# A change to a kernel

A Trainium2 kernel in raw Bass. Each change is traced through the code before it is run; then its result is given, and at the end why.

## The inputs

From the reference program:

~~~python
kernel_name = 'mk_xattn_ffn_d4_seqx_r8_2ee006'
~~~

The reference program's inputs, by name, type and shape:

~~~text
x: float32 [16, 128, 128]
ctx_1024: float32 [16, 128, 128]
pos_1xS2: int32 [1, 128]
mask_BxS2_bf1: bool [16, 128]
L0_xattn_Wq: float32 [128, 512]
L0_xattn_Wk: float32 [128, 512]
L0_xattn_Wv: float32 [128, 512]
L0_xattn_Wo: float32 [512, 128]
L0_xattn_bo: float32 [128]
L0_ffn_positions: int32 [128]
L0_ffn_theta: float32 [32]
L0_ffn_gamma1: float32 [128]
L0_ffn_gamma2: float32 [128]
L0_ffn_q_w: float32 [128, 1024]
L0_ffn_q_b: float32 [1024]
L0_ffn_k_w: float32 [128, 1024]
L0_ffn_k_b: float32 [1024]
L0_ffn_v_w: float32 [128, 1024]
L0_ffn_v_b: float32 [1024]
L0_ffn_o_w: float32 [1024, 128]
L0_ffn_o_b: float32 [128]
L0_ffn_router_w: float32 [128, 31]
L0_ffn_router_b: float32 [31]
L0_ffn_sh_w1: float32 [128, 128]
L0_ffn_sh_b1: float32 [128]
L0_ffn_sh_w2: float32 [128, 128]
L0_ffn_sh_b2: float32 [128]
L0_ffn_re_w1: float32 [31, 128, 128]
L0_ffn_re_b1: float32 [31, 128]
L0_ffn_re_w2: float32 [31, 128, 128]
L0_ffn_re_b2: float32 [31, 128]
L1_xattn_Wq: float32 [128, 128]
L1_xattn_Wk: float32 [128, 128]
L1_xattn_Wv: float32 [128, 128]
L1_xattn_Wo: float32 [128, 128]
L1_xattn_bo: float32 [128]
L1_xattn_g1: float32 [128]
L1_xattn_b1: float32 [128]
L1_xattn_g2: float32 [128]
L1_xattn_b2: float32 [128]
L1_ffn_ln1_w: float32 [128]
L1_ffn_ln2_w: float32 [128]
L1_ffn_wqkv: float32 [192, 128]
L1_ffn_wo: float32 [128, 128]
L1_ffn_gate_w: float32 [8, 128]
L1_ffn_w13: float32 [8, 512, 128]
L1_ffn_w2: float32 [8, 128, 256]
L2_xattn_W: float32 [128, 256]
L2_xattn_b: float32 [128]
L2_ffn_gate_w: bfloat16 [32, 128]
L2_ffn_bias: float32 [32]
L2_ffn_W1: bfloat16 [32, 128, 64]
L2_ffn_W3: bfloat16 [32, 128, 64]
L2_ffn_W2: bfloat16 [32, 64, 128]
L2_ffn_sw1: bfloat16 [64, 128]
L2_ffn_sw3: bfloat16 [64, 128]
L2_ffn_sw2: bfloat16 [128, 64]
L3_ffn_w_gate: float32 [384, 128]
L3_ffn_w_up: float32 [384, 128]
L3_ffn_w_down: float32 [128, 384]
~~~

## The kernel

This version passes the check below. Parts that the changes do not touch are left out, as marked.

~~~python
from contextlib import ExitStack
import math
import concourse.bass as bass
from concourse import mybir
from concourse.alu_op_type import AluOpType as ALU
ACT = mybir.ActivationFunctionType
AX_X = mybir.AxisListType.X
F32 = mybir.dt.float32
BF16 = mybir.dt.bfloat16
F32R = mybir.dt.float32r
I32 = mybir.dt.int32
U32 = mybir.dt.uint32
U8 = mybir.dt.uint8
I16 = mybir.dt.int16
P = 128
B = 16
BANK = 512
PAIRS = B // 2
HEADS = 4
EPS = 1e-5
NEG = -1e30
NONE = -3e38
GONE = -3.2e38
HIDDEN_ORDER = [0, 2, 4, 1, 3, 5]
MAGIC = 1.5 * 2.0 ** 23
QMAX = 32767.0
LAYERS = [
    dict(name="l0x", units=2, heads=8, dim=64, front=4),
    dict(name="l0f", units=4, heads=16, dim=64, front=7),
    dict(name="l1x", units=4, heads=16, dim=8, front=4),
    dict(name="l1f", units=4, heads=16, dim=8, front=3),
]
JOIN = {"l0x": 17, "l1x": 16}
AWAY = {"before": -2, "last": -1, "own": 0, "next": 1, "after": 2}
ORDER = {
    "l0x": dict(
        PE=[("S", 0, "own"), ("F", 0, "next"), ("OP", 0, "before"), ("F", 2, "next"), ("T", 0, "last"), ("F", 1, "next"),
            ("T", 1, "last"), ("F", 3, "next"), ("V", 0, "last")],
        ACT=[("F", 0, "next"), ("E", 0, "own"), ("F", 2, "next"), ("E", 1, "own"), ("F", 1, "next"), ("O", 0, "last"),
             ("F", 3, "next")],
        DVE=[("M", 0, "own"), ("M", 1, "own"), ("CS", 0, "next"), ("OP", 0, "before"), ("C", 0, "last"), ("N", 0, "own"),
             ("C", 1, "last"), ("N", 1, "own"), ("Y", 0, "after")],
        POOL=[]),
    "l0f": dict(
        PE=[("S", 0, "own"), ("V", 1, "last"), ("F", 3, "next"), ("F", 4, "next"), ("OP", 0, "last"), ("T", 0, "own"),
            ("F", 5, "next"), ("T", 1, "own"), ("F", 6, "next"), ("F", 0, "after"), ("V", 0, "own"), ("T", 2, "own"),
            ("F", 1, "after"), ("T", 3, "own"), ("F", 2, "after")],
        ACT=[("E", 0, "own"), ("O", 1, "last"), ("E", 1, "own"), ("E", 2, "own"), ("E", 3, "own"), ("F", 5, "next"),
             ("F", 6, "next"), ("F", 0, "after"), ("O", 0, "own"), ("C", 2, "own"), ("C", 3, "own")],
        DVE=[("M", 0, "own"), ("M", 1, "own"), ("M", 2, "own"), ("F", 3, "next"), ("R", 0, "own"), ("M", 3, "own"),
             ("R", 1, "own"), ("Y", 0, "after"), ("F", 4, "next"), ("C", 0, "own"), ("R", 2, "own"), ("OP", 0, "last"),
             ("C", 1, "own"), ("R", 3, "own"), ("F", 1, "after"), ("CX", 0, "own"), ("F", 2, "after")],
        POOL=[("N", 0, "own"), ("N", 1, "own"), ("N", 2, "own"), ("N", 3, "own"), ("F", 4, "next"), ("Y", 0, "after"),
              ("F", 2, "after")]),
    "l1x": dict(
# ... lines 56 to 73 stand in the diff
EXPERTS = [
    dict(name="l0m", steps=32, group=4, halves=1, gated=False, up=P, wcols=2 * P + 1, gates=32, front=5),
    dict(name="l1m", steps=8, group=2, halves=2, gated=True, up=4 * P, wcols=6 * P, gates=8, front=5),
    dict(name="l2m", steps=17, group=4, halves=1, gated=True, up=2 * P, wcols=3 * P, gates=32, front=8),
]
AHEAD = {"l0m": 3, "l1m": 4, "l2m": 4}
UP_AHEAD = 3
BEHIND = {"l0m": 1, "l1m": 2, "l2m": 2}
NORMS = {"l0x": ["r1"], "l0f": ["r12"], "l0m": ["rms"], "ctx": ["r1"], "l1x": ["r12"], "l1f": ["r12", "r1"],
         "l1m": ["rms"], "l2x": ["r1"], "l2m": ["r1"], "l3x": ["r1"], "l3m": ["r1"]}
PARTS = {n: {"l0x": [(0, 4), (4, B)], "l1x": [(0, 4), (4, B)], "l2x": [(0, 8), (8, B)], "l2m": [(0, 8), (8, B)],
             "l3x": [(4 * g, 4 * g + 4) for g in range(4)], "l3m": [(0, 8), (8, 14), (14, B)], "ctx": [(0, B)]}.get(n, [(0, 12), (12, B)]) for n in NORMS}
AFTER = {"l0x": "l0f", "l0f": "l0m", "l0m": "l1x", "l1x": "l1f", "l1f": "l1m", "l1m": "l2x", "l2m": "l3x", "l3x": "l3m"}
CHUNKS = B * P // BANK
GCOLS = 33
CAPACITY = 2 * 512 * 4 // 32
def build(nc, a, out):
    ctx = ExitStack()
    with ctx:
        def sb(name, shape, dt=F32):
            return ctx.enter_context(nc.sbuf_tensor(name, shape, dt))
        def sem(name):
            return ctx.enter_context(nc.semaphore(name))
        def pair(name):
            return [sem(f"{name}{s}") for s in range(2)]
        def bank(name):
            return ctx.enter_context(nc.psum_tensor(name, [P, BANK], F32))
        def wide(ap, n, m):
            return ap.unsqueeze(2).to_broadcast([P, n, m])
        def over(ap, n):
            return ap.unsqueeze(1).to_broadcast([P, n, ap.shape[1]])
        def split(ap, n):
            return ap.rearrange("p (n m) -> p n m", n=n)
        score_bank = [bank(f"score_bank{s}") for s in range(4)]
        turn_bank, out_bank = bank("turn_bank"), bank("out_bank")
        f_bank = [bank(f"f_bank{s}") for s in range(2)]
        s_bank, t_bank, v_bank = score_bank[0:2], score_bank[2:4], [turn_bank, out_bank]
        router_bank = s_bank[0]
        l2x_bank = score_bank
        sum_bank = f_bank + v_bank
        hid_bank = score_bank[1:4] + score_bank[0:1]
        X = sb("X", [P, B, P])
        AO = sb("AO", [P, B, P])
        Y = sb("Y", [P, B, P])
        YT = sb("YT", [P, B * P])
        CTX = sb("CTX", [P, B, P])
        with nc.sbuf_tensor("parts", [P, 6 * 8 * P], F32R) as parts:
            pass
# ... lines 122 to 159 left out
        CF = sb("CF", [P, a["cf"].shape[1]])
# ... lines 161 to 172 left out
        spread_o = W0X[:, 0, :]
# ... lines 174 to 224 left out
        before = CF[:, P:2 * P]
# ... lines 226 to 241 left out
        bo = {"l0x": BROW[:, 0:P], "l0f": BROW[:, P:2 * P], "l1x": BROW[:, 2 * P:3 * P], "l2x": BROW[:, 3 * P:4 * P]}
# ... lines 243 to 278 left out
        y_ready, aux_ready, cT_ready = pair("y_ready"), sem("aux_ready"), pair("cT_ready")
        f_full, f_drained = pair("f_full"), pair("f_drained")
        turned, regrouped, o_ready = sem("turned"), sem("regrouped"), sem("o_ready")
        oT_ready, copied_by = sem("oT_ready"), {"DVE": sem("copied_dve"), "ACT": sem("copied_act")}
        skip_ready = sem("skip_ready")
        scored, maxed, exped, normed = sem("scored"), sem("maxed"), sem("exped"), sem("normed")
        flipped, copied, weighed, gathered = sem("flipped"), sem("copied"), sem("weighed"), sem("gathered")
# ... lines 286 to 312 left out
        front_at, n = {}, 0
        for name, uses in [("l0x", 4 * B), ("l0f", 7 * B), ("l0m", 6), ("l1x", 4 * B), ("l1f", 3 * B),
                           ("l1m", 6), ("l2x", 4), ("l2m", 4), ("turn_w3", 3), ("routed3", 2)]:
            front_at[name] = n
            n += uses
        for j, L in enumerate(LAYERS):
            L["no"] = j
        unit_at = {"l0x": 0, "l0f": 2 * B, "l1x": 6 * B, "l1f": 10 * B}
        batch_at = {"l0x": 0, "l0f": B, "l1x": 2 * B, "l1f": 3 * B}
        recips_at = {"l1x": 0, "l1f": PAIRS}
        hid_at, set_at, stage_no, nh, ns = {}, {}, {}, 0, 0
        for j, M in enumerate(EXPERTS):
# ... lines 325 to 329 left out
        def place(at, per, i, s, c):
            c = at + per * s + c
            return c % 2, per * i + c // 2 + 1
        def front_use(name, c):
            c += front_at[name]
            return c % 2, c // 2 + 1
        def unit_no(L, i, s, u):
            return unit_at[L["name"]] + L["units"] * s + u + 2 * L["units"] * i
        def batch_no(L, i, s):
            return batch_at[L["name"]] + s + 2 * i
        def narrow_no(L, i, s):
            return batch_no(L, i, s) - 2 * B
        def unit_slot(L, u, s):
            return u if L["units"] == 4 else 2 * (s % 2) + u
        copies, copies_at, nc_ = {}, {}, {"DVE": 0, "ACT": 0}
        for name in ("l1x", "l1f"):
            for by in nc_:
                copies[name, by] = [u for what, u, _ in ORDER[name][by] if what == "C"]
                copies_at[name, by] = nc_[by]
                nc_[by] += B * len(copies[name, by])
        def copy_of(L, i, s, u):
            by = "DVE" if u in copies[L["name"], "DVE"] else "ACT"
# ... lines 352 to 430 left out
        def _(sp):
# ... lines 432 to 476 left out
            for b in range(2, B):
                for job in (2, 3):
                    r, k = place(front_at["l0x"], 4, b // 2 - 1, b % 2, job)
# ... lines 480 to 496 left out
            def expert_loads(M, first, beside=None, between=None):
# ... lines 498 to 529 left out
                r, k = front_use(n, M["front"])
# ... lines 531 to 577 left out
        def _(pool):
# ... lines 579 to 586 left out
            for ring in (exped, flipped, copied, weighed, roped):
                pool.sem_inc(ring, 4)
            for ring in (summed, added, regrouped, o_ready):
                pool.sem_inc(ring, 1)
            link(pool.memset(half_neg[:, :], -0.5))
            def power(name, only=None):
                for part, (lo, hi) in enumerate(PARTS[name]):
                    if only not in (None, part):
                        continue
                    if name == "l0x":
                        pool.wait_ge(rooted, 1)
                    pool.wait_ge(varied, part_at[name] + part + 1)
                    for what in NORMS[name]:
                        src, dst = (ve12, r12) if what == "r12" else (cve, cr1) if name == "ctx" else (ve, r1)
                        last = pool.tensor_tensor(dst[:, lo:hi], src[:, lo:hi], half_neg[:, lo:hi], ALU.pow)
                    if name == "l3x" or name == "l3m" and hi < B or name in ("l2x", "l2m") and part == 0:
                        link(last)
                        link(pool.tensor_tensor(less_mean[:, lo:hi], mean[:, lo:hi], r1[:, lo:hi], ALU.mult))
                        last = pool.tensor_scalar(shift[:, lo:hi], less_mean[:, lo:hi], -1.0, None, ALU.mult)
                    last.then_inc(rooted, 1)
            def attention(L):
                n = L["name"]
                def do(what, u, i, s):
                    t = s % 2
                    if n == "l0f" and what == "Y":
                        b = 2 * i + s
                        pool.wait_ge(y_ready[t], PAIRS * L["no"] + s // 2 + 1 + i)
                        pool.tensor_tensor(y_aux[t][:, :], y_tok[t][:, :], gamma1_row, ALU.mult).then_inc(aux_ready, 1)
                        pool.wait_ge(aux_ready, s + 1 + 2 * i)
                        pool.tensor_tensor(tile(AO, b), y_aux[t][:, :], CROW[:, :], ALU.add).then_inc(skip_ready, 1)
                    if what == "N":
                        c = unit_slot(L, u, s)
                        pool.wait_ge(rec_ready, unit_no(L, i, s, u) + 1)
                        probs4 = split(held[c][:, :], HEADS)
                        pool.tensor_tensor(probs4, probs4, wide(prob_rec[c][:, :], HEADS, P), ALU.mult).then_inc(normed, 1)
                    if n == "l0f" and what == "F" and u in (2, 4):
                        z, dst = u // 2 - 1, (qT, kT)[u // 2 - 1][t]
                        if isinstance(i, int) and 2 * i + s < 2:
                            pool.wait_ge(scored, unit_no(LAYERS[0], PAIRS - 1, s, 0) + LAYERS[0]["units"])
                        else:
                            pool.wait_ge(scored, unit_no(L, i, s, 0) - L["units"])
                        r, k = place(front_at[n], L["front"], i, s, u)
                        pool.wait_ge(f_drained[r], k + 1)
                        pool.tensor_tensor(dst[:, 0:BANK], rope_a[z][:, :], rope_c[z][:, :], ALU.subtract).then_inc(roped, 1)
                        pool.tensor_tensor(dst[:, BANK:2 * BANK], rope_b[z][:, :], rope_d[z][:, :], ALU.add).then_inc(roped, 1)
                    if L["dim"] == 8 and what == "Y":
                        b = 2 * i + s
                        if isinstance(b, int) and b in ((0, 2) if n == "l1x" else (0,)):
                            power(n, b // 2)
                            pool.wait_ge(rooted, part_at[n] + b // 2 + 1)
                        if isinstance(b, int) and b < 2:
                            if n == "l1f":
                                r, k = place(front_at["l1x"], L["front"], PAIRS - 1, s, 0)
                                pool.wait_ge(f_drained[r], k + 1)
                        else:
                            r, k = place(front_at[n], L["front"], i - 1, s, 0)
                            pool.wait_ge(f_drained[r], k + 1)
                        def across(ap):
                            return col(ap, b).to_broadcast([P, P])
                        if n == "l1x":
                            pool.tensor_tensor(y_tok[t][:, :], tile(X, b), across(mean), ALU.subtract)
                        last = pool.tensor_tensor(y_aux[t][:, :], tile(CTX if n == "l1x" else X, b),
                                                  across(cmean if n == "l1x" else mean), ALU.subtract)
                        last.then_inc(aux_ready, 1)
                        pool.wait_ge(aux_ready, batch_no(L, i, s) - B + 1)
                        if n == "l1x":
                            if not (isinstance(i, int) and 2 * i + s < 2):
                                pool.wait_ge(scored, unit_no(L, i, s, 0) - L["units"])
                            pool.tensor_tensor(mask_row[t], tile(MASK, b), ones_bf[:, :], ALU.mult)
                            pool.tensor_tensor(y_tok[t][:, :], y_tok[t][:, :], across(r12), ALU.mult)
                            pool.tensor_tensor(y_aux[t][:, :], y_aux[t][:, :], across(cr1), ALU.mult)
                            last = pool.tensor_tensor(tile(AO, b), tile(X, b), BOX1[:, :], ALU.add)
                        else:
                            pool.tensor_tensor(y_tok[t][:, :], y_aux[t][:, :], across(r12), ALU.mult)
                            last = pool.tensor_tensor(tile(AO, b), y_aux[t][:, :], across(r1), ALU.mult)
                        last.then_inc(y_ready[t], 1)
                return do
            def tokens_split(name):
                pool.wait_ge(y_split, CHUNKS * stage_no[name] + CHUNKS)
            def residual(name, groups=range(CHUNKS)):
                for g in groups:
                    four = slice(4 * g, 4 * g + 4)
                    if name == "l0m":
                        link(pool.tensor_tensor(Y[:, four, :], Y[:, four, :], over(gamma2_row, 4), ALU.mult))
                    link(pool.tensor_tensor(X[:, four, :], X[:, four, :], AO[:, four, :], ALU.add))
                    if name == "l0m":
                        link(pool.tensor_tensor(X[:, four, :], X[:, four, :], Y[:, four, :], ALU.add))
                    if g == CHUNKS - 1:
                        pool.sem_inc(step(name + ".x_ready"), 1)
            def gate(M, i, s, c, h):
                n, q, at = M["name"], step_no(M, i, s, c, h), (c * M["halves"] + h) % 4
                if n == "l1m" and set_is(M, i, s, 1) and c == h == 0:
                    pool.wait_ge(gated, CHUNKS * M["halves"])
                pool.wait_ge(acted, q + 1)
                if c % 2 == 0 and h == 0:
                    pool.wait_ge(gate_loaded[s % 2][c // 2], 16 * gate_loads(M, i, s))
                pool.tensor_tensor(act_sb[at][:, :], gate_rows[n][s % 2][:, BANK * c:BANK * c + BANK], act_sb[at][:, :], ALU.mult)\
                    .then_inc(gated, 1)
            def rest_of_weights(M, i, s, lo, hi):
                at = set_at["l1m"] + s + M["group"] * i
                if lo == 0:
                    if set_is(M, i, s, 1):
                        pool.wait_ge(w_split, at)
                    pool.wait_ge(w_high_made, at + 1)
                return pool.tensor_tensor(weights_part("l1m", s, 1, lo, hi), wslot(M, s)[:, lo:hi], weights_part("l1m", s, 0, lo, hi),
# ... lines 692 to 739 left out
            pool.tensor_copy(before_bf[:, :], before)
# ... lines 741 to 751 left out
            two_layers(pool, "POOL", "l0x", attention(LAYERS[0]), "l0f", attention(LAYERS[1]), ahead={("l0f", 2): behind_first})
# ... lines 753 to 787 left out
            last.then_inc(step("l1x.weights"), 1)
# ... lines 789 to 812 left out
            two_layers(pool, "POOL", "l1x", attention(LAYERS[2]), "l1f", attention(LAYERS[3]),
# ... lines 814 to 817 left out
            tokens_split("l1m")
            rest_of_weights(EXPERTS[1], 0, 1, 0, BANK)
            rest_of_weights(EXPERTS[1], 0, 1, BANK, BANK + 2 * P).then_inc(w_split, 1)
            residual("l1m")
            r, k = front_use("l0m", 4)
            pool.wait_ge(f_drained[r], k + 1)
            pool.tensor_tensor(AO[0:B, :, :], batch_rows[:, :].unsqueeze(1).to_broadcast([B, B, P]),
                               ident[0:B, 0:B].unsqueeze(2).to_broadcast([B, B, P]), ALU.mult).then_inc(step("l2x.spread"), 1)
            def gate_l1m(i, s, c, h):
                M = EXPERTS[1]
                if set_is(M, i, s, 0):
                    return
                gate(M, i, s, c, h)
                after_it = later(M, i, s, c, h, CHUNKS * M["halves"])
                if after_it and (c, h) == (2, 0):
                    rest_of_weights(M, after_it[0], after_it[1], 0, BANK)
                if after_it and (c, h) == (2, 1):
                    rest_of_weights(M, after_it[0], after_it[1], BANK, BANK + 2 * P).then_inc(w_split, 1)
            def gate_l2m(i, s, c, h):
                if not set_is(EXPERTS[2], i, s, 0):
                    gate(EXPERTS[2], i, s, c, h)
            sets(pool, EXPERTS[1], gate_l1m)
            power("l2x")
            power("l2m")
            sets(pool, EXPERTS[2], gate_l2m)
            power("l3x")
            power("l3m")
            for n, at in enumerate((2, 1, 3, 4)):
                pool.wait_ge(step("l3m.part_max"), n + 2)
                pool.partition_all_reduce(quant[:, at, 1:2], quant[:, at, 0:1], P, bass.bass_isa.ReduceOp.max)\
                    .then_inc(step("l3m.all_max"), 1)
        @block.scalar
        def _(act):
            def attention(L):
                n, units = L["name"], L["units"]
                def unit_step(what, u, i, s):
                    k = unit_no(L, i, s, u)
                    c = unit_slot(L, u, s)
                    if what == "E":
                        act.wait_ge(maxed, k + 1)
                        act.wait_ge(flipped, k + 1)
                        for m in range(HEADS):
                            sums = dict(accum_out=prob_sum[c][:, m:m + 1]) if L["dim"] == 64 else {}
                            last = act.activation(held[c][:, P * m:P * m + P], score_bank[c][:, P * m:P * m + P], ACT.Exp,
                                                  bias=top_score[c][:, m:m + 1], **sums)
                        last.then_inc(exped, 1)
                    if what == "C":
                        act.wait_ge(flipped, k + 5)
# ... lines 866 to 875 stand in the diff
                    if what == "O":
                        act.wait_ge(weighed, unit_no(L, i, s, 2 * u) + 6)
                        if u == 0:
                            act.wait_ge(summed, batch_no(L, i, s) + 1)
                        blocks = split(oT[:, 0:BANK], 4) if n == "l0x" else oT[:, :].rearrange("p (g two t) -> p two g t", two=2, t=P)[:, u]
                        act.activation(blocks, split(out_bank[:, :], 4), ACT.Copy).then_inc(gathered, 1)
                def do(what, u, i, s):
                    t = s % 2
                    if what != "F":
                        unit_step(what, u, i, s)
                        return
                    r, k = place(front_at[n], L["front"], i, s, u)
                    bk = f_bank[r]
                    if u == 0:
                        act.wait_ge(f_full[r], k + 1)
                        if n == "l1x":
                            act.activation(yT[t][:, :], bk[:, 0:P], ACT.Identity, scale=vec["l1x_g1"], bias=vec["l1x_b1"])
                            act.activation(cT[t][:, :], bk[:, P:2 * P], ACT.Identity, scale=vec["l1x_g2"],
                                           bias=vec["l1x_b2"]).then_inc(f_drained[r], 1)
                        elif n == "l1f":
                            act.activation(yT[t][:, :], bk[:, 0:P], ACT.Copy, scale=vec["l1f_ln1"]).then_inc(f_drained[r], 1)
                        elif n == "l0f":
                            act.activation(yT1[t][0:P - 1, :], bk[0:P - 1, 0:P], ACT.Copy).then_inc(f_drained[r], 1)
                        else:
                            act.activation(yT[t][:, :], bk[:, 0:P], ACT.Copy).then_inc(f_drained[r], 1)
                    if n == "l0x" and u in (1, 2):
                        act.wait_ge(f_full[r], k + 1)
                        act.activation((qT if u == 1 else kT)[t][:, 0:BANK], bk[:, :], ACT.Copy,
                                       scale=64 ** -0.5 if u == 1 else 1.0).then_inc(f_drained[r], 1)
                    if n == "l0x" and u == 3:
                        act.wait_ge(f_full[r], k + 1)
                        act.wait_ge(weighed, unit_no(L, i, s, 0) + 2)
                        act.activation(V64[t][:, 0:8, :], split(bk[:, :], 8), ACT.Copy).then_inc(f_drained[r], 1)
                    if n == "l0f" and u >= 5:
                        h0 = 8 * (u - 5)
                        if isinstance(i, int) and 2 * i + s < 2:
                            act.wait_ge(weighed, unit_no(LAYERS[0], PAIRS - 1, s, 0) + LAYERS[0]["units"] + 4)
                        else:
                            act.wait_ge(weighed, unit_no(L, i, s, 0))
                        act.wait_ge(f_full[r], k + 1)
                        act.activation(V64[t][:, h0:h0 + 8, :], split(bk[:, :], 8), ACT.Copy).then_inc(f_drained[r], 1)
                    if n == "l1x" and u == 1:
                        act.wait_ge(f_full[r], k + 1)
                        act.activation(qT[t][:, 0:P], bk[:, 0:P], ACT.Copy, scale=8 ** -0.5).then_inc(f_drained[r], 1)
                    if n == "l1x" and u == 3:
                        act.wait_ge(f_full[r], k + 1)
                        act.wait_ge(weighed, unit_no(L, i, s, 0))
                        act.activation(V8[t][:, :, 0:8], split(bk[:, 0:P], 16), ACT.Copy).then_inc(f_drained[r], 1)
                return do
            def turned_stream(n, **how):
                for g in range(4):
                    r, k = front_use(n, g)
                    act.wait_ge(f_full[r], k + 1)
                    act.activation(YT[:, BANK * g:BANK * g + BANK], f_bank[r][:, :], ACT.Copy, **how).then_inc(f_drained[r], 1)
            def experts(M):
                n, H = M["name"], M["halves"]
                def step_of(i, s, c, h):
# ... lines 933 to 941 left out
                    if set_is(M, i, s, 0) and c * H + h == 1:
                        r, k = front_use(n, M["front"])
                        act.wait_ge(f_full[r], k + 1)
                        act.activation(GT[n][:, :], f_bank[r][:, :], ACT.Copy).then_inc(f_drained[r], 1)
# ... lines 946 to 951 left out
                def round_step(i, s, c, h):
# ... lines 953 to 959 left out
                    act.activation(h_high[at % 2], hid_bank[at % 4][:, :], ACT.Copy).then_inc(h_rounded, 1)
                def prepare(i, s, c, h):
                    if n == "l1m" and (c, h) == (2, 0):
                        to = later(M, i, s, c, h, CHUNKS * H)
                        if to:
# ... lines 965 to 968 left out
                            act.activation(weights_part(n, ts, 0, 0, BANK), wslot(M, ts)[:, 0:BANK], ACT.Copy)
                            act.activation(weights_part(n, ts, 0, BANK, BANK + 2 * P), wslot(M, ts)[:, BANK:BANK + 2 * P], ACT.Copy)\
                                .then_inc(w_high_made, 1)
                    if n == "l2m" and c == 0:
                        to = later(M, i, s, c, h, CHUNKS)
                        if to:
# ... lines 975 to 978 left out
                            act.activation(weights_part(n, ts, 0, 0, 3 * P), wraw[ts][:, :], ACT.Copy).then_inc(w_split, 1)
                def take(at):
                    c = at // H
                    if 0 <= at and at % H == H - 1:
                        act.wait_ge(sum_done, last_step(M) - CHUNKS * H + 1 + at + 1)
                        act.activation(YT[:, BANK * c:BANK * c + BANK], sum_bank[c][:, :], ACT.Copy).then_inc(carried, 1)
# ... lines 985 to 993 left out
            act.activation(BT[:, :], turn_bank[0:32, 0:P], ACT.Copy).then_inc(step("l0f.bias"), 1)
            def exponentials(n, E):
                act.wait_ge(step(n + ".logits"), 1)
                act.activation(ex[:, :, 0:E], lg[:, :, 0:E], ACT.Exp).then_inc(step(n + ".exp"), 1)
                act.wait_ge(step(n + ".left"), 1)
                act.activation(sel[:, :, 0:E], left[:, :, 0:E], ACT.Exp).then_inc(step(n + ".rest"), 1)
            two_layers(act, "ACT", "l0x", attention(LAYERS[0]), "l0f", attention(LAYERS[1]), after={("l0x", 2): sines})
# ... lines 1001 to 1004 left out
            act.activation(batch_rows[:, :], f_bank[r][0:B, 0:P], ACT.Copy).then_inc(f_drained[r], 1)
            experts(EXPERTS[0])
            two_layers(act, "ACT", "l1x", attention(LAYERS[2]), "l1f", attention(LAYERS[3]))
# ... lines 1008 to 1010 left out
            act.activation(PET[:, 0:3 * P], f_bank[r][:, 0:3 * P], ACT.Copy).then_inc(f_drained[r], 1)
            exponentials("l1m", 8)
            experts(EXPERTS[1])
            def normalise(n, lo, hi, signal=".y"):
                part = next(p for p, (_, end) in enumerate(PARTS[n]) if end >= hi)
# ... lines 1016 to 1026 left out
            for g, dst in enumerate([W3T[:, 0:BANK], W3T[:, BANK:2 * BANK], W3T[:, 2 * BANK:9 * P]]):
                r, k = front_use("turn_w3", g)
                act.wait_ge(f_full[r], k + 1)
                act.activation(dst, f_bank[r][:, 0:dst.shape[1]], ACT.Copy).then_inc(f_drained[r], 1)
# ... lines 1031 to 1040 left out
            def copy3(j):
# ... lines 1042 to 1044 left out
                act.activation(turned3[j % 2], turn3[j % 2][:, 0:2 * P], ACT.Copy).then_inc(copied3, 1)
# ... lines 1046 to 1052 left out
            for j in range(2, PAIRS - 1):
                exponentials3(j)
                copy3(j - 1)
            exponentials3(PAIRS - 1)
            normalise("l3m", 0, 2)
            copy3(PAIRS - 2)
            normalise("l3m", 2, 4)
            copy3(PAIRS - 1)
# ... lines 1061 to 1068 left out
            def copies(w, c):
                for m in range(3):
                    e = 12 * (1 - w) + 3 * c + m
                    act.wait_ge(products_made, e + 1)
                    act.activation((U3, G3)[w][:, m, BANK * c:BANK * c + BANK], ring8[e % 8][:, :], ACT.Copy)\
# ... lines 1074 to 1108 left out
        def _(pe_):
# ... lines 1110 to 1113 left out
            def attention(L):
                n, units, F = L["name"], L["units"], L["front"]
                causal = n in ("l0f", "l1f")
                def drained(i, s, job):
                    r, k = place(front_at[n], F, i, s, job)
                    pe_.wait_ge(f_drained[r], k + 1)
                def front_job(i, s, u):
                    t = s % 2
                    r, k = place(front_at[n], F, i, s, u)
# ... lines 1123 to 1129 left out
                    if u == 0:
# ... lines 1131 to 1134 left out
                        pe_.wait_ge(y_ready[t], PAIRS * L["no"] + s // 2 + 1 + i)
                        last = pe_.transpose(bk[:, 0:P], y_tok[t][:, :], ident)
                        if n == "l1x":
# ... lines 1138 to 1157 left out
                    elif n == "l1x":
                        if u == 1:
                            drained(i, s, 0)
                            if isinstance(i, int) and 2 * i + s == 0:
                                pe_.wait_ge(step("l1x.weights"), 1)
# ... lines 1163 to 1183 left out
                def unit_step(what, u, i, s):
                    slot = s % 2
                    if what == "S":
                        pe_.wait_ge(exped, unit_no(L, i, s, 0) + units)
                        if L["dim"] == 8:
                            for c in range(3):
                                if not (isinstance(i, int) and 2 * i + s == 0):
                                    pe_.wait_ge(*copy_of(L, i, s - 1, c))
                                elif n == "l1f":
                                    pe_.wait_ge(*copy_of(LAYERS[2], PAIRS - 1, 1, c))
# ... lines 1194 to 1202 left out
                        if n == "l1x":
# ... lines 1204 to 1208 left out
                        for m in range(HEADS):
                            for half in range(halves):
                                at = BANK * half + P * m
                                qat, kat = (0 if n == "l1x" else at), (0 if n == "l1f" else at)
# ... lines 1213 to 1218 left out
                    if what == "T":
                        k = unit_no(L, i, s, u)
# ... lines 1221 to 1223 left out
                        else:
                            pe_.wait_ge(exped, k + 5)
                            if u == 3:
                                pe_.wait_ge(o_ready, narrow_no(L, i, s) + 1)
# ... lines 1228 to 1230 left out
                    if what == "V" and L["dim"] == 8:
                        pe_.wait_ge(*copy_of(L, i, s, u))
                        if u == 0:
                            pe_.wait_ge(added, batch_no(L, i, s) + 1)
                            drained(i, s, 3 if n == "l1x" else 2)
                        for m in range(HEADS):
                            hv = u if n == "l1f" else 4 * u + m
                            last = pe_.matmul(out_bank[32 * m:32 * m + 32, P * u:P * u + P], V8[slot][:, hv, :],
                                              held_turned[u][:, P * m:P * m + P], start=True, stop=True)
                        last.then_inc(weighed, 1)
                    if what == "OB":
                        pe_.wait_ge(gathered, 3 * B + narrow_no(L, i, s) + 1)
                        pe_.wait_ge(*copy_of(L, i, s, 3))
                        for v in range(units):
                            last = pe_.transpose(turn_bank[:, P * v:P * v + P], spread_o[:, P * v:P * v + P], ident)
                        last.then_inc(regrouped, 1)
                    if what == "OT":
                        pe_.wait_ge(o_ready, narrow_no(L, i, s) + 2)
                        pe_.transpose(out_bank[:, 0:P], o_tok[slot][:, 0:P], ident).then_inc(turned, 1)
                    if what == "OP" and L["dim"] == 8:
                        pe_.wait_ge(oT_ready, narrow_no(L, i, s) + 1)
                        w = w1x["o"] if n == "l1x" else w1f["o"]
                        pe_.matmul(out_bank[:, 0:P], oT[:, 0:P], w, start=True, stop=True).then_inc(summed, 1)
                    if what == "V" and L["dim"] == 64:
                        pe_.wait_ge(copied, unit_no(L, i, s, 2 * u) + 6)
                        if u == 0:
                            pe_.wait_ge(added, batch_no(L, i, s) + 1)
                        else:
                            pe_.wait_ge(gathered, B + 2 * s + 1 + 4 * i)
# ... lines 1260 to 1262 left out
                        for m in range(HEADS):
                            for c in range(2):
                                h = 2 * m + c if n == "l0x" else 4 * m + 2 * u + c
                                last = pe_.matmul(out_bank[64 * c:64 * c + 64, P * m:P * m + P], V64[slot][:, h, :],
                                                  held_turned[unit_slot(L, 2 * u + c, s)][:, P * m:P * m + P],
                                                  start=True, stop=True)
                                if m == HEADS - 1:
                                    last.then_inc(weighed, 1)
                    if what == "OP" and L["dim"] == 64:
                        pe_.wait_ge(gathered, B + 2 * s + 2 + 4 * i if n == "l0f" else s + 1 + 2 * i)
# ... lines 1273 to 1275 left out
                        for m in range(count):
                            last = pe_.matmul(out_bank[:, 0:P], oT[:, P * m:P * m + P], w[:, P * m:P * m + P],
                                              start=(m == 0), stop=(m == count - 1))
                        last.then_inc(summed, 1)
                def do(what, u, i, s):
                    if what == "F":
# ... lines 1282 to 1314 left out
            def experts(M):
# ... lines 1316 to 1337 left out
                def turn_gates():
                    E = M["gates"]
                    pe_.wait_ge(step(n + ".gates"), 1)
                    bk, full = front_begin(n, M["front"])
                    for m in range(4):
                        for g in range(CHUNKS):
                            last = pe_.matmul(bk[32 * g:32 * g + E, P * m:P * m + P], GATES[:, 4 * g + m, 0:E], ident,
                                              start=True, stop=True)
                    last.then_inc(full, 1)
                    for g in (M["front"] - 1, M["front"]):
                        r, k = front_use(n, g)
                        pe_.wait_ge(f_drained[r], k + 1)
                    for g in range(CHUNKS if n == "l1m" else 0):
                        rows = slice(32 * g, 32 * g + E)
                        pe_.matmul(sum_bank[g][:, :], ident[rows, 32 * g:32 * g + 1].to_broadcast([E, P]), GT[n][rows, :],
# ... lines 1353 to 1402 left out
            for _ in range(12):
                pe_.matmul(out_bank[:, :], ones_bf[:, :], ones_bf[:, :].unsqueeze(1).to_broadcast([P, 4, P]), start=True, stop=True)
            pe_.wait_ge(in_c, 16 * 3)
            pe_.transpose(turn_bank[0:32, 0:P], VEC[:, 8:40], ident).then_inc(step("l0f.bias"), 1)
            two_layers(pe_, "PE", "l0x", attention(LAYERS[0]), "l0f", attention(LAYERS[1]))
# ... lines 1408 to 1420 left out
            two_layers(pe_, "PE", "l1x", attention(LAYERS[2]), "l1f", attention(LAYERS[3]))
# ... lines 1422 to 1529 left out
            for j in range(2, PAIRS):
# ... lines 1531 to 1535 left out
            weigh3(PAIRS - 2)
            turn_probs3(PAIRS - 1)
            weigh3(PAIRS - 1)
# ... lines 1539 to 1575 left out
        def _(dve):
# ... lines 1577 to 1590 left out
                u, d, m, sq = (x[:, lo:hi] for x in (t0, t1, ms, srow2))
                stats, mu, v, v1 = (cst, cmean, cvar, cve) if name == "ctx" else (st, mean, var, ve)
                stats, mu, v, v1 = stats[:, lo:hi, :], mu[:, lo:hi], v[:, lo:hi], v1[:, lo:hi]
                dve.tensor_tensor(u, stats[:, :, 1], stats[:, :, 4], ALU.add)
                dve.tensor_tensor(d, stats[:, :, 1], stats[:, :, 4], ALU.subtract)
                link(dve.tensor_tensor(m, stats[:, :, 2], stats[:, :, 5], ALU.add))
                dve.tensor_scalar(mu, u, 0.5, None, ALU.mult)
                link(dve.tensor_tensor(sq, d, d, ALU.mult))
                link(dve.scalar_tensor_tensor(v, sq, 32.0, m, ALU.mult, ALU.add))
                for what in NORMS[name]:
                    if what == "rms":
                        link(dve.tensor_tensor(u, mu, mu, ALU.mult))
                        link(dve.scalar_tensor_tensor(u, v, 1.0 / P, u, ALU.mult, ALU.add))
                        last = dve.tensor_scalar(v1, u, EPS, None, ALU.add)
                    elif what == "r12":
                        last = dve.tensor_scalar(ve12[:, lo:hi], v, (1.0 + EPS) / P, EPS * EPS, ALU.mult, ALU.add)
                    else:
                        last = dve.tensor_scalar(v1, v, 1.0 / P, EPS, ALU.mult, ALU.add)
                last.then_inc(varied, 1)
            def powered(name, part):
                dve.wait_ge(rooted, part_at[name] + part + 1)
            def normalise(n, src, centred, groups=range(4)):
                for g in groups:
                    powered(n, 0 if 4 * g + 4 <= PARTS[n][0][1] else 1)
                    for b in range(4 * g, 4 * g + 4):
                        if centred:
                            last = dve.tensor_scalar(Y[:, b, :], src[:, b, :], mean[:, b:b + 1], r1[:, b:b + 1], ALU.subtract, ALU.mult)
                        else:
                            last = dve.tensor_scalar(Y[:, b, :], src[:, b, :], r1[:, b:b + 1], None, ALU.mult)
                    last.then_inc(step(n + ".y"), 1)
            def attention(L):
                n, units = L["name"], L["units"]
                def unit_step(what, u, i, s, b):
                    k = unit_no(L, i, s, u)
                    c = unit_slot(L, u, s)
                    if what == "M":
                        dve.wait_ge(scored, unit_no(L, i, s, 0) + units)
                        dve.tensor_reduce(top_score[c][:, :], split(score_bank[c][:, :], HEADS), AX_X, ALU.max, negate=True)\
                            .then_inc(maxed, 1)
                    if what in ("N", "R"):
                        dve.wait_ge(exped, k + 5)
                        dve.reciprocal(prob_rec[c][:, :], prob_sum[c][:, :]).then_inc(rec_ready, 1)
                    if what == "N":
                        dve.wait_ge(rec_ready, k + 1)
                        probs4 = split(held[c][:, :], HEADS)
                        dve.tensor_tensor(probs4, probs4, wide(prob_rec[c][:, :], HEADS, P), ALU.mult).then_inc(normed, 1)
                    if what == "C":
                        dve.wait_ge(flipped, k + 5)
# ... lines 1639 to 1644 stand in the diff
                        o = split(turn_bank[:, :], 16)
                        dve.reciprocal(recips[t][:, :], o[:, :, 8]).then_inc(recip_ready[t], 1)
                        dve.wait_ge(recip_ready[t], recips_at[n] + s // 2 + 1 + i)
                        dst = split(o_tok[t][:, 0:P], 16)
                        by = wide(recips[t][:, :], 16, 8)
                        if n == "l1x":
                            dve.scalar_tensor_tensor(dst, o[:, :, 0:8], col(NANF, b), by, ALU.mult, ALU.mult).then_inc(o_ready, 1)
                        else:
                            dve.tensor_tensor(dst, o[:, :, 0:8], by, ALU.mult).then_inc(o_ready, 1)
                    if what == "OP":
                        dve.wait_ge(summed, batch_no(L, i, s) + 2)
                        dst = AO if n in ("l0f", "l1f") else X
                        if L["dim"] == 64:
                            dve.wait_ge(skip_ready, s + 2 + 2 * i if n == "l0f" else 1)
                        dve.tensor_tensor(tile(dst, b), out_bank[:, 0:P], tile(AO, b), ALU.add).then_inc(added, 1)
                        dve.wait_ge(added, batch_no(L, i, s) + 2)
                        dve.tensor_copy(waited[:, 1:2], waited[:, 0:1])
                        measure(dst, b)
                def do(what, u, i, s):
                    b, slot = 2 * i + s, s % 2
                    if what == "CS":
                        dve.wait_ge(cT_ready[slot], 16 * (s // 2 + 1) + 16 * i)
                        dve.tensor_reduce(col(csum, b), cT[slot][:, :], AX_X, ALU.add).then_inc(csum_made, 1)
                    if what == "CX":
                        if isinstance(b, int) and b == 0:
                            dve.wait_ge(in_w1, 16 * 36)
                        measure(CTX, b, cst)
                    if what == "Y":
                        if n == "l0f" and isinstance(b, int) and b == 0:
                            dve.wait_ge(step("setup.tables"), 1)
                            dve.wait_ge(in_rows, 16 * 18)
                            powered(n, 0)
                        if n == "l0f" and not (isinstance(b, int) and b < 2):
                            dve.wait_ge(aux_ready, s - 1 + 2 * i)
                        last = dve.tensor_scalar(y_tok[slot][:, :], tile(X, b), col(mean, b),
                                                 col(r12 if n == "l0f" else r1, b), ALU.subtract, ALU.mult)
                        last.then_inc(y_ready[slot], 1)
                    if what == "F":
                        front_job(i, s, u, b)
                    if what not in ("CS", "CX", "Y", "F"):
                        unit_step(what, u, i, s, b)
                def front_job(i, s, u, b):
                    t = s % 2
                    r, k = place(front_at[n], L["front"], i, s, u)
                    bk = f_bank[r]
                    four = split(bk[:, :], 4)
                    if n == "l0f" and 1 <= u <= 4:
                        z = (u - 1) // 2
# ... lines 1693 to 1703 left out
                    if n == "l1x" and u == 2:
# ... lines 1705 to 1707 left out
                    if n == "l1f" and u == 2:
                        dve.wait_ge(f_full[r], k + 1)
                        dve.wait_ge(weighed, unit_no(L, i, s, 0))
# ... lines 1711 to 1721 left out
            def largest8(src, E):
                for b in range(B):
                    last = dve.max(top8[:, b, :], src[:, b, 0:E])
# ... lines 1725 to 1729 left out
            def row_scale(dst, src, by, E):
                return dve.tensor_tensor(dst, src, wide(by, B, E), ALU.mult)
            def softmax_gates(n, E, k, bias, exact):
                dve.wait_ge(step(n + ".routed"), 1)
                logits = split(router_bank[:, :], B)[:, :, 0:E]
                if bias is not None:
                    link(dve.tensor_tensor(lg[:, :, 0:E], logits, over(bias, B), ALU.add))
                else:
                    link(dve.tensor_copy(lg[:, :, 0:E], logits))
                dve.sem_inc(step(n + ".router_read"), 1)
                largest8(lg, E)
# ... lines 1741 to 1743 left out
                link(dve.tensor_tensor(lg[:, :, 0:E], lg[:, :, 0:E], wide(top8[:, :, 0], B, E), ALU.subtract))
                dve.sem_inc(step(n + ".logits"), 1)
                take_largest(lg, sought, E + 8 - k).then_inc(step(n + ".left"), 1)
                dve.wait_ge(step(n + ".exp"), 1)
                if not exact:
                    link(dve.tensor_reduce(srow0, ex[:, :, 0:E], AX_X, ALU.add))
                    link(dve.reciprocal(srow1, srow0))
                dve.wait_ge(step(n + ".rest"), 1)
                link(dve.tensor_tensor(ex[:, :, 0:E], ex[:, :, 0:E], sel[:, :, 0:E], ALU.subtract))
                if exact:
                    link(dve.tensor_reduce(srow0, ex[:, :, 0:E], AX_X, ALU.add))
                    link(dve.reciprocal(srow1, srow0))
                link(row_scale(GATES[:, :, 0:E], ex[:, :, 0:E], srow1, E))
# ... lines 1757 to 1869 left out
            two_layers(dve, "DVE", "l0x", attention(LAYERS[0]), "l0f", attention(LAYERS[1]),
# ... lines 1871 to 1884 left out
            two_layers(dve, "DVE", "l1x", attention(LAYERS[2]), "l1f", attention(LAYERS[3]),
                       ahead={("l1x", B - 2): lambda: variances("l1f", 0), ("l1f", B - 1): lambda: variances("l1m", 0),
                              ("l1f", B + 1): lambda: normalise("l1m", AO, False, range(3)),
                              ("l1f", B - 3): steps_of_weights},
                       after={("l1x", B + 1): lambda: variances("l1f", 1)})
# ... lines 1890 to 1962 left out
            for j in range(2, PAIRS):
# ... lines 1964 to 1969 left out
            add3(PAIRS - 2)
# ... lines 1971 to 1987 left out
            add3(PAIRS - 1)
# ... lines 1989 to 2182 left out
~~~

## The check

Each version is built for the chip and then run in the instruction-level simulator with its race detector on. The run must end, and the outputs must be finite and agree with the reference within bounds. A version can fail by a data race, a semaphore race, a deadlock, NaN or inf, wrong values, a read of memory that it has not written, or a refusal by the build. The simulator fills memory that was never written with NaN and refuses most reads of bytes that still belong to an earlier tile.

## Change 1, to the kernel above

~~~diff
--- before.py
+++ after.py
@@ -56,18 +56,18 @@
         PE=[("S", 0, "own"), ("OP", 0, "before"), ("F", 1, "next"), ("V", 0, "last"), ("V", 1, "last"), ("V", 2, "last"),
             ("V", 3, "last"), ("F", 2, "next"), ("T", 0, "own"), ("T", 1, "own"), ("OB", 0, "last"), ("F", 3, "next"),
             ("F", 0, "after"), ("T", 2, "own"), ("OT", 0, "last"), ("T", 3, "own")],
-        ACT=[("F", 0, "next"), ("E", 0, "own"), ("E", 1, "own"), ("SP", 0, "last"), ("F", 1, "next"), ("E", 2, "own"),
-             ("E", 3, "own"), ("F", 3, "next"), ("OT", 0, "last"), ("C", 3, "own")],
-        DVE=[("M", 0, "own"), ("OP", 0, "before"), ("M", 1, "own"), ("M", 2, "own"), ("M", 3, "own"), ("F", 2, "next"),
-             ("C", 0, "own"), ("C", 1, "own"), ("OB", 0, "last"), ("C", 2, "own")],
+        ACT=[("F", 0, "next"), ("E", 0, "own"), ("E", 1, "own"), ("F", 1, "next"), ("E", 2, "own"),
+             ("E", 3, "own"), ("F", 3, "next"), ("OT", 0, "last"), ("C", 2, "own"), ("C", 3, "own")],
+        DVE=[("M", 0, "own"), ("OP", 0, "before"), ("M", 1, "own"), ("M", 2, "own"), ("M", 3, "own"), ("SP", 0, "last"), ("F", 2, "next"),
+             ("C", 0, "own"), ("C", 1, "own"), ("OB", 0, "last")],
         POOL=[("Y", 0, "after")]),
     "l1f": dict(
         PE=[("S", 0, "own"), ("OP", 0, "before"), ("F", 1, "next"), ("V", 0, "last"), ("V", 1, "last"), ("V", 2, "last"),
             ("V", 3, "last"), ("F", 2, "next"), ("T", 0, "own"), ("T", 1, "own"), ("OB", 0, "last"),
             ("F", 0, "after"), ("T", 2, "own"), ("OT", 0, "last"), ("T", 3, "own")],
-        ACT=[("F", 0, "next"), ("E", 0, "own"), ("E", 1, "own"), ("SP", 0, "last"), ("E", 2, "own"), ("E", 3, "own"),
+        ACT=[("F", 0, "next"), ("E", 0, "own"), ("E", 1, "own"), ("E", 2, "own"), ("E", 3, "own"),
              ("C", 2, "own"), ("OT", 0, "last"), ("C", 3, "own")],
-        DVE=[("M", 0, "own"), ("OP", 0, "before"), ("M", 1, "own"), ("M", 2, "own"), ("M", 3, "own"), ("F", 1, "next"),
+        DVE=[("M", 0, "own"), ("OP", 0, "before"), ("M", 1, "own"), ("M", 2, "own"), ("M", 3, "own"), ("SP", 0, "last"), ("F", 1, "next"),
              ("C", 0, "own"), ("C", 1, "own"), ("OB", 0, "last"), ("F", 2, "next")],
         POOL=[("Y", 0, "after")]),
 }
@@ -866,10 +866,6 @@
                         act.wait_ge(weighed, k - u % 2 + 2 if L["dim"] == 64 else k + 1)
                         act.activation(held_turned[c][:, :], turn_dest(L, u)[:, :], ACT.Copy)\
                             .then_inc(copied if L["dim"] == 64 else copied_by["ACT"], 1)
-                    if what == "SP":
-                        act.wait_ge(weighed, unit_no(L, i, s, 0) + 8)
-                        act.wait_ge(regrouped, narrow_no(L, i, s) + 1)
-                        act.activation(spread_o[:, :], out_bank[:, :], ACT.Copy).then_inc(gathered, 1)
                     if what == "OT":
                         act.wait_ge(turned, narrow_no(L, i, s) + 1)
                         act.activation(oT[:, 0:P], out_bank[:, 0:P], ACT.Copy).then_inc(oT_ready, 1)
@@ -1639,6 +1635,10 @@
                         dve.wait_ge(weighed, k - u % 2 + 2 if L["dim"] == 64 else k + 1)
                         dve.tensor_copy(held_turned[c][:, :], turn_dest(L, u)[:, :])\
                             .then_inc(copied if L["dim"] == 64 else copied_by["DVE"], 1)
+                    if what == "SP":
+                        dve.wait_ge(weighed, unit_no(L, i, s, 0) + 8)
+                        dve.wait_ge(regrouped, narrow_no(L, i, s) + 1)
+                        dve.tensor_copy(spread_o[:, :], out_bank[:, :]).then_inc(gathered, 1)
                     if what == "OB":
                         t = s % 2
                         dve.wait_ge(regrouped, narrow_no(L, i, s) + 2)
~~~

### Trace

1. The diff, hunk by hunk.
   - `ORDER["l1x"]`: ACT loses `("SP", 0, "last")` and gains `("C", 2, "own")` before `("C", 3, "own")`. DVE gains SP after `("M", 3, "own")` and loses C 2.
   - `ORDER["l1f"]`: SP moves from ACT to DVE, after M 3. The C split stays 0, 1 on DVE and 2, 3 on ACT.
   - ACT `unit_step`: the SP body is removed, with its waits on `weighed` and `regrouped` and its increment of `gathered`.
   - DVE `unit_step`: SP returns as `dve.tensor_copy(spread_o[:, :], out_bank[:, :])`, with the same waits and increment. Memory touched: `out_bank`, `spread_o` (`W0X[:, 0, :]`), `held_turned[2]`, and the source of copy 2.

2. Dispatch and legality. In the DVE `do`, `if what not in ("CS", "CX", "Y", "F")` sends SP to `unit_step`, where `L`, `i`, `s` and both number functions are in scope. The operands are one PSUM bank read and one SBUF write. The Trainium skill's PSUM page allows VectorE to read PSUM, and there is one tensor input. `spread_o` received the same 512 columns from ACT's Copy. The operand is legal.

3. `weighed` for SP. Pool puts 4 on `weighed` first. With dim 8 each V adds one, on its last matmul. For l1x batch 0, `unit_no` is 6*16 = 96, and SP waits for 104 = 4 + 96 + 4, so all four V of that batch. For batch 1 the wait is 108; for batch 15 it is 164. V writes four 32-partition groups in columns `P * u`, so the whole bank is written before the copy reads it. Closed by `weighed, unit_no(L, i, s, 0) + 8`.

4. Can DVE overwrite `spread_o` while PE still transposes the previous batch? Pool starts `regrouped` at 1 and every OB adds one after its transposes. `narrow_no` is 0 for l1x batch 0 (wait 1), 1 for batch 1 (wait 2, one OB done), 16 for l1f batch 0 (wait 17), and 31 at the end (wait 32). Each wait covers the previous OB. Closed by `regrouped, narrow_no(L, i, s) + 1`.
   `W0X` by its name held earlier layer data. Any PE read of it during l0x precedes the l1x V on the PE queue, and matmuls complete in order there, so the `weighed` wait orders DVE after those reads too.

5. `gathered` now has two incrementing engines. Could a wait be met by a mixture? The O steps on ACT give 16 in l0x and 32 in l0f, 48 in all. PE's last l0f OP waits for `B + 2 * s + 2 + 4 * i` = 16 + 2 + 2 + 28 = 48 (i = 7, s = 1). Only later does PE run l1x V, and DVE's SP waits on those V. All ACT increments therefore precede the first DVE increment. OB then waits for `3 * B + narrow_no + 1`: 49, 50, up to 80, one DVE increment each. Consecutive SPs are on one queue and also separated by `regrouped`. No alternative set of increments reaches a wait.

6. `out_bank` users. DVE's OP before reads it and increments `added`; V 0 of last waits `added`, then PE writes; SP reads. PE's next write is OT, after `o_ready, narrow_no + 2`. That count comes from DVE's OB, which waits on PE's OB, which waits on `gathered` from SP. ACT reads the bank in OT only after `turned`. PE's OP follows `oT_ready`, and DVE reads after `summed`. No two engines can be in the bank together, which the PSUM page's collision warning requires.

7. What did ACT lose with SP's two waits? Later ACT work needs its own ordering.
   - E 2 and E 3 wait `maxed` and `flipped, k + 1`, so the previous transposes of `held` are complete.
   - C 2 and C 3 write `held_turned`, read by V of last; they wait `weighed, k + 1`. For l1x batch 1 unit 2, k = 102 and the wait is 103 = 4 + 96 + 3: V 2 of batch 0 is done.
   - F 3 waits `weighed, unit_no(L, i, s, 0)`. For batch 2 that is 104, all V of batch 0, the previous user of that `V8` slot.
   - F 1 writes `qT`; its PE job stands after S own on PE, so `f_full` implies the earlier S finished.
   Nothing leans on the removed waits.

8. Copy 2 on ACT in l1x. The lists become DVE [0, 1] and ACT [2, 3], built by `copies[name, by]`; `copies_at` for l1f becomes 32 and 32, where it was 48 and 16. `copy_of` picks the engine from the lists; its return line is left out. Its printed callers take semaphore and count together, `pe_.wait_ge(*copy_of(...))`, so S of the next batch and V 2 follow the new engine. The C body on ACT already serves unit 2 in l1f: it waits `flipped, k + 5` and increments `copied_by["ACT"]`. The transpose count is per unit, so T 2 is covered.
   The removed DVE C 2 stood last in its period. M of the next period waits `scored`, and that S waits both the copies and `exped`, so neither the score banks nor `top_score` lose an order.

9. Deadlock in a middle l1x period (own = b). DVE: M 0, OP before, M 1 to 3, SP last, F 2 next, C 0, C 1, OB last. SP needs V 0 to 3 of b-1. PE reaches them after S, OP before and F 1 next. V needs `added` (DVE's earlier OP), copies of b-1 (previous period) and drained F 3 of b-1 (ACT, previous period). None is behind SP.
   PE F 2 next reuses the slot of F 0, drained by ACT at its start. PE OB last needs SP and copy 3 of b-1. PE F 0 after reuses F 2's slot, drained by DVE after SP; this holds because V precedes it on PE.

10. ACT in the same period: F 0, E 0, E 1, F 1, E 2, E 3 need only M steps ahead of SP. OT last needs PE's OT, hence DVE's OB, which needs C 0 and C 1 from T 0 and T 1. T 2 precedes OT on PE, so C 2 after OT finds its transpose finished. T 3 waits `o_ready, narrow_no + 1`, given by OB last. No edge returns from C 2 to DVE within the period.

11. l1f periods. V needs `drained(i, s, 2)`, DVE's F 2 at the end of the previous period. F 1 on DVE now follows SP, while PE issues F 1 before V, so V does not wait for that drain. PE F 0 after, which shares F 1's slot, follows V and F 2. No cycle there.
    At the border, own = l1f batch 0 has SP of l1x batch 15 as last, in DVE's list for both layers. The merging in `two_layers` is left out; both lists agree, so neither choice drops or doubles SP.
    At the first period no batch precedes, and at the tail SP needs only V.

12. Weighing. The riskiest access is DVE's write of `spread_o` with the shared `gathered`; it closes by `regrouped, narrow_no(L, i, s) + 1` and by PE's earlier wait for 48. The moved copy closes through `copy_of`. The remaining risk lies in the omitted return of `copy_of` and in `two_layers`. No printed line yields a fault, so the forecast is a pass.

Verdict before the run: it passes the check (chance of passing: 88 in 100).

### Result

The version failed with a data race.

~~~text
RaceCondition: Single-core race (core 0)
WRITE(y_aux1) without proper synchronization with prior op READ(y_aux1) which is PE instruction #4056, but this WRITE is only synchronized with PE instructions through #4053.
Prior Instruction I-10264 :  PE Matmult out=[dt.float32@f_bank0_set+128:[[512, 128], [1, 128]]] in=[dt.float32@CF_set:[[900, 128], [1, 128]], dt.float32@y_aux1_set:[[128, 128], [1, 128]]] start_tensor_calc=True stop_tensor_calc=True is_transpose=True tile_size=(128, 128) tile_position=(0, 0)  update:S[f_full0]++1
Current Instruction I-1359 :  PL TensorTensor wait:S[f_drained1]>=115 out=[dt.float32@y_aux1_set:[[128, 128], [1, 128]]] in=[dt.float32@X_set+128:[[2048, 128], [1, 128]], dt.float32@small_set+1:[[240, 128], [0, 128]]] op=AluOpType.subtract  update:S[aux_ready]++1
~~~

## Trying a fix

Pool's I-1359 overwrites `y_aux1` for l1f batch 1 while PE #4056, likely l1x batch 15's second job 0 transpose, may still read it. The guard mixes `front_at["l1x"]` = 182 with l1f's `L["front"]` = 3: job 185, ring 1, k = 114, wait 115. With l1x's front of 4 it is job 186, ring 0, k = 122, wait 123; batch 14 needs 121, not 114. Formerly DVE's C 2 of batch 13 waited for T 2, behind that F 0 on PE, and likely passed the order through `variances("l1f", 0)` and `rooted`. Moving C 2 in l1x to ACT exposed the slip. The wait must cover the last l1x transpose of each slot, so its stride is mended; moving C 2 back would only mask it. No other printed `place` mixes layers.

~~~diff
--- before.py
+++ after.py
@@ -637,5 +637,5 @@
                         if isinstance(b, int) and b < 2:
                             if n == "l1f":
-                                r, k = place(front_at["l1x"], L["front"], PAIRS - 1, s, 0)
+                                r, k = place(front_at["l1x"], LAYERS[2]["front"], PAIRS - 1, s, 0)
                                 pool.wait_ge(f_drained[r], k + 1)
                         else:
~~~

Pool now waits for `f_drained[0]` at 121 and 123, which ACT gives after `f_full` for job 0 of l1x batches 14 and 15, so both transposes have finished. ACT runs those F 0 steps a period before the matching Pool Y, and neither depends on the l1f Y, so no deadlock should arise. The remaining risk is another order that DVE's old C 2 supplied through left-out code. Chance of passing: 88 in 100.

The patched version passed the check.

The run confirms that the wait computed with l1x's own front removes the reported race and brings no deadlock. It does not test the path by which the order held before, which the cause calls likely since it rests on left-out lines; the patched version was not run on a chip. The patch cures the fault. It keeps the whole change; Pool's write now waits for ACT's drain of the transposes, which comes after their reads.

## Why change 1 failed

A reused buffer may be written only after its last reader, so a guard across a layer border needs the base and the stride of the same layer. `place` computes `per * i` from the stride. With the wrong one the wait for l1f batch 1 named the drain of l1x batch 11, job 1, which says nothing of batch 15. Before the change, DVE's wait on `flipped` likely carried the order, through the hook at `("l1x", B - 2)` and `varied`.

The Trainium skill's architecture page calls unsynchronised access to the same memory a real hazard, so on a chip the transpose could read overwritten data; that was not run.

The trace in hindsight. Step 8 went wrong. It asked what removing DVE's C 2 loses and stopped at "neither the score banks nor `top_score` lose an order", assuming M was the only later work relying on it. No step visited Pool's `Y`, which the change does not edit.

The printed code was enough to raise the doubt, so step 12's "No printed line yields a fault" is false too, though `two_layers` and the transpose of `y_aux` are left out. The arguments of Pool's `place` are printed, and recounting them shows a wait on the wrong ring. That leaves Pool's order to `varied`, a DVE signal, and the l1x PE list shows F 0 after standing before T 2 and behind OB. Step 7's "Nothing leans on the removed waits" covered only the waits taken from ACT; the `flipped` wait taken from DVE was likely the one leaned on.

Steps 9 and 11 also misdate the drains that V needs: F 3 and F 2 of b-1 run as `next` in period b-2, not in the previous period, which is earlier still and leaves their conclusions standing. The other counts of steps 3, 4, 5 and 8 recount correctly.

To carry over. When a step moves off an engine, list the waits that engine loses and follow its later signals to every other engine that relied on them. Recompute the explicit guards of reused buffers at layer borders, where one layer's base may be paired with another layer's stride.
